# A change to a kernel

A Trainium2 kernel in raw Bass. Each change is traced through the code before it is run; then its result is given, and at the end why.

## The inputs

From the reference program:

~~~python
kernel_name = 'mk_conv_preact_d2_conv_nhwc64_f3f681'
_drawn_inputs = setup_inputs
def setup_inputs(seed: int = 0):
    np.random.seed(seed)
    _w = jnp.asarray
    def _rec_inputs():
        import jax
        import jax.numpy as jnp
        _gk = jax.random.key(seed)
        x = -0.000125 + 0.9999 * jax.random.normal(jax.random.fold_in(_gk, 1), (8, 256, 256, 64), jnp.float32)
        return x
    x = _rec_inputs()
    def _L0_conv_setup():
        import jax, jax.numpy as jnp
        import numpy as np
        N, R, C_IN, C_OUT, MODES = (8, 256, 64, 64, 16)
        key = jax.random.key(seed)
        k1, k2, k3, k4, k5 = jax.random.split(key, 5)
        std = 1.0 / (C_IN * C_OUT) * np.sqrt(2.0)
        return {'X': jax.random.normal(k1, (N, R, R, C_IN), dtype=jnp.float32), 'W_res': jax.random.normal(k2, (C_IN, C_OUT), dtype=jnp.float32) / np.sqrt(C_IN), 'b_res': jax.random.normal(k3, (C_OUT,), dtype=jnp.float32) * 0.01, 'fw0': jax.random.normal(k4, (C_IN, C_OUT, MODES, MODES, 2), dtype=jnp.float32) * std, 'fw1': jax.random.normal(k5, (C_IN, C_OUT, MODES, MODES, 2), dtype=jnp.float32) * std}
    _L0_conv_all = _L0_conv_setup()
    _L0_conv_in = {k: v for k, v in _L0_conv_all.items() if k in ('W_res', 'b_res', 'fw0', 'fw1', )}
    del _L0_conv_all
    def _L1_conv_setup():
        import jax, jax.numpy as jnp
        import numpy as np
        M0F, M0B, M1 = (16, 16, 17)
        key = jax.random.key(seed)
        k1, k2, k3 = jax.random.split(key, 3)
        X = jax.random.normal(k1, (16, 128, 128, 64), dtype=jnp.float32)
        kernel_re = jax.random.uniform(k2, (32, 17, 64, 64), dtype=jnp.float32)
        kernel_im = jax.random.uniform(k3, (32, 17, 64, 64), dtype=jnp.float32)
        return {'X': X, 'kernel_re': kernel_re, 'kernel_im': kernel_im}
    _L1_conv_all = _L1_conv_setup()
    _L1_conv_in = {k: v for k, v in _L1_conv_all.items() if k in ('kernel_re', 'kernel_im', )}
    del _L1_conv_all
    return {
        "x": x,
        "L0_conv_W_res": _L0_conv_in["W_res"],
        "L0_conv_b_res": _L0_conv_in["b_res"],
        "L0_conv_fw0": _L0_conv_in["fw0"],
        "L0_conv_fw1": _L0_conv_in["fw1"],
        "L1_conv_kernel_re": _L1_conv_in["kernel_re"],
        "L1_conv_kernel_im": _L1_conv_in["kernel_im"],
    }
def setup_inputs(seed=0):
    import zlib
    import numpy as np
    out = dict(_drawn_inputs(seed))
    spreads = {}
    factors = {'L0_conv_b_res': 8.0, 'L0_conv_fw0': 64.0, 'L0_conv_fw1': 64.0}
    for name, (base, spread) in spreads.items():
        noise = np.random.default_rng([zlib.crc32(name.encode()), seed]).standard_normal(out[name].shape)
        drawn = base * np.exp(spread * noise) if base else spread * noise
        out[name] = jnp.asarray(drawn.astype(out[name].dtype))
    for name, factor in factors.items():
        out[name] = (out[name] * factor).astype(out[name].dtype)
    return out
~~~

## The kernel

This version passes the check below. Parts that the changes do not touch are left out, as marked.

~~~python
from contextlib import ExitStack
import numpy as np
import concourse.bass as bass
from concourse import mybir
F32 = mybir.dt.float32
F32R = mybir.dt.float32r
ALU = mybir.AluOpType
ACT = mybir.ActivationFunctionType
AX = mybir.AxisListType
P = 128
B, H, W, C = 8, 256, 256, 64
J = W // P
JC = J * C
HALF = H // P
KX = 32
RI = 2
PIX = H * W
EPS = 1e-5
ROWS = 16
CHUNKS = H // ROWS
UNIT = CHUNKS // HALF
NCH = B * CHUNKS
BROWS = 4
BANKS = ROWS // BROWS
NB = BROWS * JC
SLOTS = 4
GC = 4
# ... lines 28 to 31 left out
        self.NG = groups
# ... lines 33 to 39 left out
        self.RR = C // (groups * GC)
# ... lines 41 to 43 left out
def tables():
# ... lines 45 to 53 left out
    for n, lay in enumerate((L0, L1)):
# ... lines 55 to 58 left out
        m = np.tile(np.where(ky == 0, 1.0, 2.0), 2) / PIX
# ... lines 60 to 68 left out
class Tiles:
    def __init__(self, nc, tag):
        self.nc, self.tag, self.stack = nc, tag, ExitStack()
    def __enter__(self):
        return self
    def __exit__(self, *a):
        return self.stack.__exit__(*a)
    def sb(self, name, shape, dt=F32):
        return self.stack.enter_context(self.nc.sbuf_tensor(f"{self.tag}_{name}", shape, dt))
    def ps(self, name, shape):
        return self.stack.enter_context(self.nc.psum_tensor(f"{self.tag}_{name}", shape, F32))
    def sem(self, name):
        return self.stack.enter_context(self.nc.semaphore(f"{self.tag}_{name}"))
    def sems(self, name, n):
        return [self.sem(f"{name}{i}") for i in range(n)]
def settle(eng, sem):
    eng.sem_inc(sem, 1)
def load_rows(eng, dst, src, sem):
    for h in range(0, ROWS, ROWS // 2):
        eng.dma_start(dst[:, h:h + ROWS // 2], src[:, h:h + ROWS // 2]).then_inc(sem, 16)
LOADED = 32
# ... lines 90 to 99 left out
            def _(sp):
                for dst, src in pairs:
                    sp.dma_start(dst[:], src).then_inc(loaded, 16)
                sp.wait_ge(hi_done, 1)
                for j in range(J):
                    sp.dma_start(k["wdiag"][j * C:(j + 1) * C, j * C:(j + 1) * C], d["W_res"]).then_inc(loaded, 16)
                sp.dma_start(k["wres"][:], d["W_res"]).then_inc(loaded, 16)
                sp.dma_start(k["bias"][:], d["b_res"].rearrange("(a c) -> a c", a=1).broadcast_to([B, C])).then_inc(loaded, 16)
                sp.wait_ge(loaded, 16 * (len(pairs) + J + 2))
            @block.vector
            def _(dve):
                nc.vector.memset(k["wdiag"][:], 0.0).then_inc(hi_done, 1)
                dve.wait_ge(loaded, 16 * (len(pairs) + J + 2))
                nc.vector.tensor_copy(hi0[:], raw[0][:]).then_inc(hi_done, 1)
                nc.vector.tensor_copy(k["inv_w1h"][:], raw[1][:]).then_inc(hi_done, 1)
                dve.wait_ge(hi_done, 3)
                nc.vector.tensor_copy(k["inv_w0"][0:C], raw[0][0:C]).then_inc(split, 1)
                nc.vector.tensor_tensor(k["inv_w0"][C:P], raw[0][C:P], hi0[C:P].bitcast(F32), ALU.subtract).then_inc(split, 1)
                nc.vector.tensor_tensor(k["inv_w1l"][:], raw[1][:], k["inv_w1h"][:].bitcast(F32), ALU.subtract).then_inc(split, 1)
def forward_w0(nc, lay, k, x_dram, t_dram, sq, fw_dram, fw_loaded):
    with Tiles(nc, "a") as t:
        x = t.sb("x", [P, SLOTS, ROWS, JC])
        q = t.sb("q", [P, 2, ROWS, JC])
        part = t.sb("part", [P, UNIT, C])
# ... lines 124 to 127 left out
        summed, copied, squared, reduced, final, tick = (t.sem(n) for n in names)
        PAIRS = SLOTS // 2
        N = NCH // SLOTS
        with nc.Block() as block:
            @block.sync
            def _(sp):
                with sp.Fori(0, N) as i:
                    for s in range(SLOTS):
                        if s % 2 == 0:
                            sp.wait_ge(summed, PAIRS * i + s // 2 + 1)
                            settle(sp, tick)
                            sp.wait_ge(squared, SLOTS * i + s + 2)
                        load_rows(sp, x[:, s], x_dram[SLOTS * i + s], loaded[s])
            @block.gpsimd
            def _(pool):
                with pool.Fori(0, N) as i:
                    for r in range(PAIRS):
                        pool.wait_ge(copied, PAIRS * i + r + 1 + 2)
                        for g in range(4):
                            pool.dma_start(t_dram[4 * (PAIRS * i + r) + g], ts[32 * g:32 * g + lay.KYR, r].rearrange("p (h c) -> p h c", c=C)).then_inc(stored[r], 16)
                for r in range(PAIRS):
                    pool.wait_ge(stored[r], 64 * N)
            @block.tensor
            def _(pe):
                pe.sem_inc(summed, PAIRS)
                with pe.Fori(0, N) as i:
                    for r in range(PAIRS):
                        for s in (2 * r, 2 * r + 1):
                            pe.wait_ge(loaded[s], LOADED * (i + 1))
                        pe.wait_ge(copied, PAIRS * i + r + 1)
                        for j in range(J):
                            for g in range(4):
                                s, h = 2 * r + g // 2, 8 * (g % 2)
                                mm = nc.tensor.matmul(tp[32 * g:32 * g + lay.KYR, r], k["fwd_w0"][:, j * lay.KYR:(j + 1) * lay.KYR],
                                                      x[:, s, h:h + 8, j * C:(j + 1) * C], start=(j == 0), stop=(j == J - 1))
                        mm.then_inc(summed, 1)
            @block.scalar
            def _(act):
                act.sem_inc(copied, PAIRS)
                act.sem_inc(squared, SLOTS)
                for half in range(2):
                    for o in range(0, C, C // 4):
                        cols = slice(o * L0.M, (o + C // 4) * L0.M)
                        act.dma_start(k["fw"][half * C:(half + 1) * C, cols], fw_dram[half][:, cols]).then_inc(fw_loaded, 16)
                with act.Fori(0, N) as i:
                    for s in range(SLOTS):
                        act.wait_ge(loaded[s], LOADED * (i + 1))
                        act.wait_ge(reduced, SLOTS * i + s + 1)
                        nc.scalar.activation(q[:, s % 2], x[:, s], ACT.Square).then_inc(squared, 1)
                        if s % 2:
                            r = s // 2
                            act.wait_ge(summed, PAIRS * i + r + 1 + PAIRS)
                            act.wait_ge(stored[r], 64 * i)
                            nc.scalar.activation(ts[:, r], tp[:, r], ACT.Copy).then_inc(copied, 1)
            @block.vector
            def _(dve):
                dve.sem_inc(reduced, 2)
                with dve.Fori(0, B * HALF) as u:
                    for s in range(UNIT):
                        dve.wait_ge(squared, UNIT * u + s + 1 + SLOTS)
                        if s == 0:
                            dve.wait_ge(final, u)
                        nc.vector.tensor_reduce(part[:, s], q[:, s % 2].rearrange("p h (j c) -> p c h j", j=J),
                                                AX.XY, ALU.add).then_inc(reduced, 1)
                    dve.wait_ge(reduced, UNIT * (u + 1) + 2)
                    nc.vector.tensor_reduce(sq[:, u], part[:].rearrange("p n c -> p c n"), AX.X, ALU.add).then_inc(final, 1)
def forward_h(nc, lay, tag, k, t_dram, xh_dram):
    with Tiles(nc, tag) as t:
        u = t.sb("u", [P, 2, HALF, lay.KYR * C])
        xs = t.sb("xs", [2 * KX, 2, lay.KY * C])
        NP = len(lay.pieces)
# ... lines 199 to 201 left out
        with nc.Block() as block:
            @block.sync
            def _(sp):
                with sp.Fori(0, B // 2) as i:
                    for s in range(2):
                        sp.wait_ge(summed, 2 * i + s + 1)
                        for half in range(HALF):
                            sp.dma_start(u[:, s, half], t_dram[HALF * (2 * i + s) + half]).then_inc(loaded[s], 16)
            @block.tensor
            def _(pe):
                pe.sem_inc(summed, 2)
                with pe.Fori(0, B // 2) as i:
                    for s in range(2):
                        pe.wait_ge(loaded[s], 16 * HALF * (i + 1))
                        pe.wait_ge(copied, 2 * i + s + 1)
                        for n, (a, e) in enumerate(lay.pieces):
                            for half in range(HALF):
                                for cs in range(2):
                                    tab = k["fwd_h"][:, (half * 2 + cs) * 2 * KX:(half * 2 + cs + 1) * 2 * KX]
                                    mm = nc.tensor.matmul(ps[0:2 * KX, s, n, 0:(e - a) * C], tab,
                                                          u[:, s, half, (cs * lay.KY + a) * C:(cs * lay.KY + e) * C],
                                                          start=(half == 0 and cs == 0), stop=(half == HALF - 1 and cs == 1))
                        mm.then_inc(summed, 1)
            @block.scalar
            def _(act):
                act.sem_inc(copied, 2)
                with act.Fori(0, B // 2) as i:
                    for s in range(2):
                        act.wait_ge(summed, 2 * i + s + 1 + 2)
                        act.wait_ge(stored[s], 16 * 4 * i)
                        for n, (a, e) in enumerate(lay.pieces):
                            last = nc.scalar.activation(xs[:, s, a * C:e * C], ps[0:2 * KX, s, n, 0:(e - a) * C], ACT.Copy)
                        last.then_inc(copied, 1)
            @block.gpsimd
            def _(pool):
                with pool.Fori(0, B // 2) as i:
                    for s in range(2):
                        pool.wait_ge(copied, 2 * i + s + 1 + 2)
                        for half in range(2):
                            for ri in range(RI):
                                row = ri * KX + half * KX // 2
                                pool.dma_start(xh_dram[half][ri][2 * i + s], xs[row:row + KX // 2, s]).then_inc(stored[s], 16)
                for s in range(2):
                    pool.wait_ge(stored[s], 16 * 4 * (B // 2))
def mix_modes(nc, lay, tag, k, sq, xh_dram, y_dram, weights):
    M, NQ, R, RM = lay.M, lay.NQ, lay.R, lay.RM
    Q2 = 2
    NT = NQ // Q2
    LOOP = (R - 1) // 2
    YS = 4
    with Tiles(nc, tag) as t:
# ... lines 253 to 259 left out
        py = t.ps("py", [P, 2, 512])
        names = ("xl", "statistic_mm", "statistic", "turned", "scaled", "dc", "staged", "mixed", "copied", "zeroed", "ready", "tick")
        S = {n: t.sem(n) for n in names}
# ... lines 263 to 265 left out
        with nc.Block() as block:
            @block.sync
            def _(sp):
                for half in range(2):
                    sp.dma_start(xl[:, :, half], xh_dram[half]).then_inc(S["xl"], 16)
                wt.sync(sp)
            @block.gpsimd
            def _(pool):
                def store(r, z, n):
                    pool.wait_ge(S["ready"], r + 1)
                    for half in range(2):
                        for g in range(4):
                            pool.dma_start(y_dram[half * 4 + g][r], ys[32 * g:32 * g + RI * B, z, half]).then_inc(stored[z], 16)
                with pool.Fori(0, R // YS) as i:
                    for z in range(YS):
                        store(YS * i + z, z, i)
                for r in range(R // YS * YS, R):
                    store(r, r % YS, r // YS)
                for z in range(YS):
                    pool.wait_ge(stored[z], 16 * 8 * len(range(z, R, YS)))
            @block.tensor
            def _(pe):
                pe.sem_inc(S["mixed"], 1)
                pe.wait_ge(S["xl"], 32)
                def turn(q):
                    return nc.tensor.transpose(pt[:, (q // Q2) % 2, (q % Q2) * P:(q % Q2 + 1) * P],
                                               xl[:, q].rearrange("p a c -> p (a c)"), k["ident"][:])
                def mix_round(r, z):
                    wt.tensor(pe, r, z)
                    pe.wait_ge(S["staged"], r + 1)
                    pe.wait_ge(S["copied"], r)
                    settle(pe, S["tick"])
                    for m in range(RM):
                        for part in range(2):
                            for g in range(4):
                                for half in range(2):
                                    rows = slice(half * C, half * C + C)
                                    out = py[32 * g:32 * g + RI * B, half, (z * RM + m) * C:(z * RM + m + 1) * C]
                                    lhs = xr[rows, z, g, m, 1 - part:3 - part]
                                    mm = nc.tensor.matmul(out, lhs, wt.rhs(half, g, m, part, z), start=(part == 0),
                                                          stop=(part == 1), skip_group_check=True)
                    mm.then_inc(S["mixed"], 1)
                pe.wait_ge(S["zeroed"], 1)
                for b in range(B):
                    for half in range(HALF):
                        nc.tensor.matmul(py[0:C, 0, b:b + 1], sq[:, HALF * b + half], k["ones"][:, 0:1], start=(half == 0),
                                         stop=(half == HALF - 1), skip_group_check=True)
                for q in range(Q2):
                    turn(q).then_inc(S["turned"], 1)
                pe.wait_ge(S["statistic"], 2)
                nc.tensor.matmul(py[:, 1, 0:2 * B], k["pairs"][:], st[0:C, DC:SSQ + 1], start=True, stop=True,
                                 skip_group_check=True).then_inc(S["statistic_mm"], 1)
                if lay is L0:
                    pe.wait_ge(S["statistic"], 9)
                    nc.tensor.matmul(py[0:B, 1, 128:128 + C], st[0:C, SHIFT], k["wres"][:], start=True, stop=True,
                                     skip_group_check=True).then_inc(S["statistic_mm"], 1)
                for n in range(1, NT):
                    if n >= 2:
                        pe.wait_ge(S["scaled"], n - 1)
                    for q in range(Q2 * n, Q2 * n + Q2):
                        turn(q).then_inc(S["turned"], 1)
                wt.tensor_start(pe)
                with pe.Fori(0, LOOP) as i:
                    for z in range(2):
                        wt.tensor_next(pe, 2 * i + z + 1, 1 - z, i + z)
                        mix_round(2 * i + z, z)
                for r in range(2 * LOOP, R):
                    if r + 1 < R:
                        wt.tensor_next(pe, r + 1, (r + 1) % 2, (r + 1) // 2)
                    mix_round(r, r % 2)
            @block.scalar
            def _(act):
                act.wait_ge(S["statistic"], 6)
                nc.scalar.activation(st[:, SD], st[:, VAR], ACT.Sqrt).then_inc(S["statistic"], 1)
                wt.scalar(act)
            @block.vector
            def _(dve):
                nc.vector.memset(py[:], 0.0).then_inc(S["zeroed"], 1)
                dve.wait_ge(S["turned"], Q2)
                first = pt[:, 0, 0:P].rearrange("p (r b m) -> p r b m", r=RI, b=B)
                nc.vector.tensor_copy(st[0:C, DC], first[0:C, 0, :, 0]).then_inc(S["statistic"], 1)
                nc.vector.tensor_copy(st[0:C, SSQ], py[0:C, 0, 0:B]).then_inc(S["statistic"], 1)
                dve.wait_ge(S["statistic_mm"], 1)
                n = 1.0 / (2 * PIX)
                nc.vector.tensor_scalar(st[:, MEAN], py[:, 1, 0:B], n, None, ALU.mult).then_inc(S["statistic"], 1)
                nc.vector.tensor_scalar(st[:, EX2], py[:, 1, B:2 * B], n, EPS, ALU.mult, ALU.add).then_inc(S["statistic"], 1)
                dve.wait_ge(S["statistic"], 4)
                nc.vector.tensor_tensor(st[:, MSQ], st[:, MEAN], st[:, MEAN], ALU.mult).then_inc(S["statistic"], 1)
# ... lines 354 to 363 left out
                for n in range(NT):
                    dve.wait_ge(S["turned"], Q2 * (n + 1))
                    for q in range(Q2):
                        for ri in range(RI):
                            src = pt[:, n % 2, q * P:(q + 1) * P].rearrange("p (r b m) -> p r m b", r=RI, b=B)[:, ri]
                            last = nc.vector.tensor_tensor(by_q[:, Q2 * n + q, ri], src, scale, ALU.mult)
                    last.then_inc(S["scaled"], 1)
                dve.wait_ge(S["scaled"], NT)
                dve.wait_ge(S["statistic"], 10)
# ... lines 373 to 383 left out
                def stage(r, z):
                    for m in range(RM):
                        nc.vector.tensor_copy(xr[:, z, :, m, 1:3].rearrange("p g s b -> p g (s b)"), by_round[:, r, :, m])
                        last = nc.vector.tensor_scalar(xr[:, z, :, m, 0], by_round[:, r, :, m, B:2 * B], -1.0, None, ALU.mult)
                    last.then_inc(S["staged"], 1)
                def copy_out(r, z, y, n):
                    dve.wait_ge(S["mixed"], r + 2)
# ... lines 391 to 401 left out
                def round_(r, z, y, n):
                    if not (isinstance(r, int) and r + 1 >= R):
                        dve.wait_ge(S["mixed"], r + 1)
                        stage(r + 1, 1 - z)
                    copy_out(r, z, y, n)
# ... lines 407 to 409 left out
                FULL = (R - 1) // YS
# ... lines 411 to 413 left out
                for r in range(YS * FULL, R):
                    round_(r, r % 2, r % YS, r // YS)
def each_round(eng, lay, body):
    with eng.Fori(0, lay.R // 2) as i:
        for z in range(2):
            body(2 * i + z, z)
    if lay.R % 2:
        body(lay.R - 1, 0)
class weights0:
    def __init__(self, nc, lay, t, k, S):
        self.nc, self.lay, self.k, self.S = nc, lay, k, S
        self.w = t.sb("w", [P, 2, 4 * lay.RM, RI * C])
        self.packed = t.sem("w_packed")
    def sync(self, sp):
        pass
    def tensor_start(self, pe):
        pass
    def tensor_next(self, pe, r, z, n):
        pass
    def tensor(self, pe, r, z):
        pe.wait_ge(self.packed, r + 1)
    def scalar(self, act):
        lay = self.lay
        act.wait_ge(self.k["fw_loaded"], 16 * 8)
        by_round = self.k["fw"][:].rearrange("p (o g r x) -> p r g x o", o=C, g=4, r=lay.R)
        def body(r, z):
            act.wait_ge(self.S["mixed"], r)
            dst = self.w[:, z].rearrange("p (g m) (i o) -> p g (m i) o", g=4, i=RI)
            self.nc.scalar.activation(dst, by_round[:, r], ACT.Copy).then_inc(self.packed, 1)
        each_round(act, lay, body)
    def rhs(self, half, g, m, part, z):
        return self.w[half * C:half * C + C, z, g * self.lay.RM + m, part * C:part * C + C]
class weights1:
    def __init__(self, nc, lay, t, k, S):
        self.nc, self.lay, self.k, self.S = nc, lay, k, S
        self.raw = t.sb("raw", [P, 2, 4 * lay.RM, 2, C])
        self.w = t.sb("w", [P, 2, 4 * lay.RM, P])
        self.ps = t.ps("pw", [P, 4, 512])
        self.loaded = t.sems("w_loaded", 2)
        self.turned, self.copied = t.sem("w_turned"), t.sem("w_copied")
    def sync(self, sp):
        def body(r, z):
            sp.wait_ge(self.turned, 4 * r)
            for ri in range(RI):
                for half in range(2):
                    for g in range(4):
                        sp.dma_start(self.raw[ri * C:(ri + 1) * C, z, 4 * g:4 * g + 4, half],
                                     self.k["kernel"][ri][half * 4 + g][r]).then_inc(self.loaded[z], 16)
        each_round(sp, self.lay, body)
    def tensor_start(self, pe):
        pe.sem_inc(self.turned, 4)
        self.tensor_next(pe, 0, 0, 0)
    def tensor_next(self, pe, r, z, n):
        pe.wait_ge(self.loaded[z], 256 * (n + 1))
        for b in range(4):
            pe.wait_ge(self.copied, 4 * r + b + 1)
            for q in range(4 * b, 4 * b + 4):
                mm = self.nc.tensor.transpose(self.ps[:, b, (q % 4) * P:(q % 4 + 1) * P], self.raw[:, z, q].rearrange("p a c -> p (a c)"), self.k["ident"][:])
            mm.then_inc(self.turned, 1)
    def tensor(self, pe, r, z):
        pe.wait_ge(self.copied, 4 * r + 8)
    def scalar(self, act):
        act.sem_inc(self.copied, 4)
        def body(r, z):
            act.wait_ge(self.S["mixed"], r)
            for b in range(4):
                act.wait_ge(self.turned, 4 * r + b + 5)
                self.nc.scalar.activation(self.w[:, z, 4 * b:4 * b + 4].rearrange("p q c -> p (q c)"), self.ps[:, b],
                                          ACT.Copy).then_inc(self.copied, 1)
        each_round(act, self.lay, body)
    def rhs(self, half, g, m, part, z):
        return self.w[half * C:half * C + C, z, g * self.lay.RM + m, part * C:part * C + C]
class InverseH:
    def __init__(self, nc, lay, t, k, y_dram):
        self.nc, self.lay, self.k, self.y_dram = nc, lay, k, y_dram
        self.gap = lay.LO > lay.KYR
        self.y = t.sb("y", [RI * KX, 2, lay.KY, C])
        self.g = t.sb("g", [P, 2, P, C], F32R)
        self.tab = t.sb("tab", [RI * KX, P])
        self.ps = t.ps("pg", [P, 512])
        self.loaded, self.ready = t.sem("y_loaded"), t.sem("y_ready")
        self.summed, self.hi, self.lo, self.zeroed = (t.sem("g_" + n) for n in ("summed", "hi", "lo", "zeroed"))
        self.doubled = t.sems("g_doubled", 2)
        self.tick, self.tick_sp = t.sem("g_tick"), t.sem("g_tick_sp")
    def load(self, sp, b, v):
        sp.wait_ge(self.summed, self.lay.RR * v + 1)
        settle(sp, self.tick_sp)
        sp.wait_ge(self.ready, 2 * v + 1)
        for cs in range(2):
            for ri in range(RI):
                src = self.y_dram[ri if cs == 0 else 1 - ri][b]
                sp.dma_start(self.y[ri * KX:(ri + 1) * KX, cs].rearrange("p k c -> p (k c)"), src).then_inc(self.loaded, 16)
    def start_tensor(self, pe):
        pe.sem_inc(self.summed, 1)
    def start_vector(self, dve):
        dve.sem_inc(self.lo, 1)
        dve.sem_inc(self.ready, 1)
        if self.gap:
            self.nc.vector.memset(self.g[:].bitcast(F32), 0.0).then_inc(self.zeroed, 1)
    def prepare(self, dve, v, half):
        dve.wait_ge(self.summed, self.lay.RR * v + 1)
        self.nc.vector.tensor_copy(self.tab[:], self.k["inv_h"][:, half * P:(half + 1) * P] if isinstance(half, int)
                                   else self.k["inv_h"][:].rearrange("p (a h) -> p a h", a=HALF)[:, half]).then_inc(self.ready, 1)
        dve.wait_ge(self.loaded, 64 * (v + 1))
        self.nc.vector.tensor_scalar(self.y[0:KX, 1], self.y[0:KX, 1], -1.0, None, ALU.mult).then_inc(self.ready, 1)
    def tensor(self, pe, r, v):
        lay = self.lay
        pe.wait_ge(self.ready, 2 * v + 3)
        pe.wait_ge(self.lo, lay.NG * (lay.RR * v + r) + 1)
        settle(pe, self.tick)
        for cc in range(GC):
            for g in range(lay.NG):
                c = (g * lay.RR + r) * GC + cc
                mm = self.nc.tensor.matmul(self.ps[lay.GP * g:lay.GP * g + lay.KYR, cc * P:(cc + 1) * P],
                                           self.y[:, :, :, c].rearrange("p s k -> p (s k)"), self.tab[:],
                                           start=True, stop=True, skip_group_check=True)
        mm.then_inc(self.summed, 1)
    def piece(self, r, g):
        lay = self.lay
        c = (g * lay.RR + r) * GC
        return self.ps[lay.GP * g:lay.GP * g + lay.KYR].rearrange("p (c h) -> p h c", h=P), slice(c, c + GC)
    def high(self, act, r, g, v, slot):
        lay = self.lay
        if g == 0:
            if self.gap:
                act.wait_ge(self.zeroed, 1)
            act.wait_ge(self.summed, lay.RR * v + r + 2)
        src, cols = self.piece(r, g)
        self.nc.scalar.activation(self.g[0:lay.KYR, slot, :, cols], src, ACT.Copy).then_inc(self.hi, 1)
    def low(self, dve, r, g, v, slot):
        lay = self.lay
        dve.wait_ge(self.hi, lay.NG * (lay.RR * v + r) + g + 1)
        src, cols = self.piece(r, g)
        self.nc.vector.tensor_tensor(self.g[lay.LO:lay.LO + lay.KYR, slot, :, cols], src,
                                     self.g[0:lay.KYR, slot, :, cols].bitcast(F32), ALU.subtract).then_inc(self.lo, 1)
    def complete(self, eng, v):
        eng.wait_ge(self.lo, self.lay.NG * self.lay.RR * (v + 1) + 1)
    def double(self, sp, v, slot):
        self.complete(sp, v)
        rows = 2 * self.lay.LO
        sp.dma_start(self.g[rows:2 * rows, slot].rearrange("p h c -> p (h c)").bitcast(F32),
                     self.g[0:rows, slot].rearrange("p h c -> p (h c)").bitcast(F32)).then_inc(self.doubled[slot], 16)
    def inverse_w1(self, tab, z, slot, row):
        out = z.rearrange("p (h j c) -> p j h c", j=J, c=C)
        for j in range(J):
            mm = self.nc.tensor.matmul(out[:, j], tab[:, j * P:(j + 1) * P], self.g[:, slot, row:row + BROWS],
                                       start=(j == 0), stop=True, skip_group_check=True)
        return mm
    def inverse_w(self, tables, z, slot, row):
        lay = self.lay
        out = z.rearrange("p (h j c) -> p j h c", j=J, c=C)
        for n, tab in enumerate(tables):
            for j in range(J):
                mm = self.nc.tensor.matmul(out[:, j], tab[:, j * P:(j + 1) * P], self.g[0:lay.K, slot, row:row + BROWS],
                                           start=(n == 0 and j == 0), stop=(n == 1), skip_group_check=True)
        return mm
def pixels0(nc, lay, k, x_dram, y_dram, x1_dram, t_dram, sq):
    NU = B * HALF
    STEPS = UNIT * BANKS
    HR = ROWS // 2
    with Tiles(nc, "b") as t:
# ... lines 575 to 578 left out
        part = t.sb("part", [P, 2 * UNIT, C])
        ts = t.sb("ts", [P, 2, 512])
        pt = t.ps("pt", [P, 2, NB])
        z = t.ps("z", [P, BANKS, NB])
        tp = t.ps("tp", [P, 512])
        G = InverseH(nc, lay, t, k, y_dram)
        loaded, x1_stored, t_stored = t.sems("loaded", SLOTS), t.sems("x1_stored", SLOTS), t.sems("t_stored", 2)
        names = ("turned", "turned_copied", "pixels", "silu", "added", "summed", "t_copied", "squared", "reduced", "final")
        turned, turned_copied, pixels, silu, added, summed, t_copied, squared, reduced, final = (t.sem(n) for n in names)
        APART = lay.NG + 2
        sums_at = {2 + APART * r: r for r in range(lay.RR)}
        high_at = {2 + APART * r + 1 + g: (r, g) for r in range(lay.RR) for g in range(lay.NG)}
        low_at = {2 + APART * r + 2 + g: (r, g) for r in range(lay.RR) for g in range(lay.NG)}
        DOUBLE_AT = UNIT - 1
        assert max(low_at) < BANKS * DOUBLE_AT
        def units(eng, body):
            with eng.Fori(0, NU - 1) as u:
                body(u, False)
            body(NU - 1, True)
        with nc.Block() as block:
            @block.sync
            def _(sp):
                for s in range(SLOTS):
                    sp.sem_inc(x1_stored[s], 16)
                for s in range(2):
                    sp.sem_inc(t_stored[s], 32)
                def x1_store(n, s):
                    sp.wait_ge(added, 2 * (n + 1))
                    sp.dma_start(x1_dram[n], x1[:, s % SLOTS].rearrange("p h c -> p (h c)")).then_inc(x1_stored[s % SLOTS], 16)
                def t_store(n, s):
                    sp.wait_ge(t_copied, n + 2)
                    for g in range(2):
                        sp.dma_start(t_dram[2 * n + g], ts[C * g:C * g + L1.KYR, s % 2].rearrange("p (h c) -> p h c", c=C)).then_inc(t_stored[s % 2], 16)
                def unit(u, slot, first, last):
                    if not last:
                        G.load(sp, (u + 1) // HALF, u + 1)
                    for s in range(UNIT):
                        n = UNIT * u + s
                        if not (first and s == 0):
                            sp.wait_ge(added, 2 * n)
                        if not (last and s + 3 >= UNIT):
                            load_rows(sp, x[:, (s + 3) % SLOTS], x_dram[n + 3], loaded[(s + 3) % SLOTS])
                        if not (first and s < 1):
                            x1_store(n - 1, s + SLOTS - 1)
                        if not (first and s < 2):
                            t_store(n - 2, s)
                        if s == DOUBLE_AT and not last:
                            G.double(sp, u + 1, slot)
                G.load(sp, 0, 0)
                for s in range(SLOTS - 1):
                    load_rows(sp, x[:, s], x_dram[s], loaded[s])
                G.double(sp, 0, 0)
                unit(0, 1, True, False)
                with sp.Fori(0, (NU - 2) // 2) as i:
                    unit(2 * i + 1, 0, False, False)
                    unit(2 * i + 2, 1, False, False)
                unit(NU - 1, 0, False, True)
                x1_store(NCH - 1, SLOTS - 1)
                t_store(NCH - 2, 0)
                t_store(NCH - 1, 1)
                for s in range(SLOTS):
                    sp.wait_ge(x1_stored[s], 16 * (NCH // SLOTS + 1))
                for s in range(2):
                    sp.wait_ge(t_stored[s], 32 * (NCH // 2 + 1))
            @block.tensor
            def _(pe):
                pe.sem_inc(summed, SLOTS)
                G.start_tensor(pe)
                for r in range(lay.RR):
                    G.tensor(pe, r, 0)
                def turn(u, i):
                    s, m = i // BANKS, i % BANKS
                    if m == 0:
                        pe.wait_ge(loaded[s % SLOTS], LOADED * (2 * u + s // SLOTS + 1))
                    for h in range(BROWS):
                        tr = nc.tensor.transpose(pt[:, m % 2, h * P:(h + 1) * P], x[:, s % SLOTS, BROWS * m + h], k["ident"][:])
                    tr.then_inc(turned, 1)
                def forward(u, s):
                    n = UNIT * u + s
                    pe.wait_ge(added, 2 * n + 2)
                    pe.wait_ge(t_copied, n + 1)
                    for j in range(J):
                        for g in range(2):
                            mm = nc.tensor.matmul(tp[C * g:C * g + L1.KYR], k["fwd_w1"][:, j * L1.KYR:(j + 1) * L1.KYR],
                                                  x1[:, s % SLOTS, 8 * g:8 * g + 8, j * C:(j + 1) * C], start=(j == 0), stop=(j == J - 1))
                    mm.then_inc(summed, 1)
                def body(u, slot, last):
                    turn(u, 0)
                    pe.wait_ge(G.doubled[slot], 16 * (u // 2 + 1))
                    for i in range(STEPS):
                        s, m = i // BANKS, i % BANKS
                        bank = STEPS * u + i
                        if i + 1 < STEPS:
                            turn(u, i + 1)
                        pe.wait_ge(silu, bank + 1)
                        G.inverse_w1(k["inv_w0"], z[:, m], slot, ROWS * s + BROWS * m)
                        pe.wait_ge(turned_copied, bank + 1)
                        for h in range(BROWS):
                            cols = slice(h * P, (h + 1) * P)
                            mm = nc.tensor.matmul(z[:, m, cols], xt[:, m % 2, cols], k["wscaled"][:, u // HALF],
                                                  start=False, stop=True, skip_group_check=True)
                        mm.then_inc(pixels, 1)
                        if m == 2 and s:
                            forward(u, s - 1)
                        if i in sums_at and not last:
                            G.tensor(pe, sums_at[i], u + 1)
                    forward(u, UNIT - 1)
                with pe.Fori(0, (NU - 2) // 2) as i:
                    body(2 * i, 0, False)
                    body(2 * i + 1, 1, False)
                body(NU - 2, 0, False)
                body(NU - 1, 1, True)
            @block.scalar
            def _(act):
                act.sem_inc(silu, BANKS)
                act.sem_inc(t_copied, 1)
                act.sem_inc(squared, 2 * SLOTS)
                for r in range(lay.RR):
                    for g in range(lay.NG):
                        G.high(act, r, g, 0, 0)
                def square(u, s, half):
                    n = 2 * (UNIT * u + s) + half
                    act.wait_ge(added, n + 1)
                    act.wait_ge(reduced, n + 1)
                    nc.scalar.activation(q[:, half], x1[:, s % SLOTS, HR * half:HR * (half + 1)], ACT.Square).then_inc(squared, 1)
                def t_copy(u, s):
                    act.wait_ge(summed, UNIT * u + s + 1 + SLOTS)
                    act.wait_ge(t_stored[s % 2], 32 * (UNIT // 2) * u + 32 * (s // 2) + 32)
                    for g in range(2):
                        rows = slice(C * g, C * g + L1.KYR)
                        last = nc.scalar.activation(ts[rows, s % 2], tp[rows], ACT.Copy)
                    last.then_inc(t_copied, 1)
                def body(u, last):
                    for i in range(STEPS):
                        s, m = i // BANKS, i % BANKS
                        n = UNIT * u + s
                        act.wait_ge(pixels, STEPS * u + i + 1)
                        if m == 0:
                            act.wait_ge(summed, n + 1)
                            act.wait_ge(squared, 2 * n + 2)
                            act.wait_ge(x1_stored[s % SLOTS], 32 * u + 16 * (s // SLOTS) + 16)
                        nc.scalar.activation(x1[:, s % SLOTS, BROWS * m:BROWS * (m + 1)].rearrange("p h c -> p (h c)"),
                                             z[:, m], ACT.Silu).then_inc(silu, 1)
                        if i in high_at and not last:
                            G.high(act, *high_at[i], u + 1, (u + 1) % 2)
                        if s and m in (0, 2):
                            square(u, s - 1, m // 2)
                        if s and m == 3:
                            t_copy(u, s - 1)
                    square(u, UNIT - 1, 0)
                    square(u, UNIT - 1, 1)
                    t_copy(u, UNIT - 1)
                units(act, body)
            @block.gpsimd
            def _(pool):
                with pool.Fori(0, NU) as u:
                    for s in range(UNIT):
                        for half in range(2):
                            rows = slice(HR * half, HR * (half + 1))
                            pool.wait_ge(silu, BANKS * (UNIT * u + s + 1) + 2 * (half + 1))
                            nc.gpsimd.tensor_tensor(x1[:, s % SLOTS, rows], x1[:, s % SLOTS, rows], x[:, s % SLOTS, rows],
                                                    ALU.add).then_inc(added, 1)
            @block.vector
            def _(dve):
                dve.sem_inc(reduced, 2)
                dve.sem_inc(final, 1)
                G.start_vector(dve)
                G.prepare(dve, 0, 0)
                for r in range(lay.RR):
                    for g in range(lay.NG):
                        G.low(dve, r, g, 0, 0)
                def reduce(u, s, half):
                    if s == 0 and half == 0:
                        dve.wait_ge(final, u + 1)
                    dve.wait_ge(squared, 2 * (UNIT * u + s) + half + 1 + 2 * SLOTS)
                    nc.vector.tensor_reduce(part[:, 2 * s + half], q[:, half].rearrange("p h (j c) -> p c h j", j=J),
                                            AX.XY, ALU.add).then_inc(reduced, 1)
                def body(u, last):
                    for i in range(STEPS):
                        s, m = i // BANKS, i % BANKS
                        dve.wait_ge(turned, STEPS * u + i + 1)
                        nc.vector.tensor_copy(xt[:, m % 2], pt[:, m % 2]).then_inc(turned_copied, 1)
                        if i == 0 and not last:
                            G.prepare(dve, u + 1, (u + 1) % HALF)
                        if i in low_at and not last:
                            G.low(dve, *low_at[i], u + 1, (u + 1) % 2)
                        if s and m == 1:
                            reduce(u, s - 1, 0)
                        if s and m == 3:
                            reduce(u, s - 1, 1)
                    reduce(u, UNIT - 1, 0)
                    reduce(u, UNIT - 1, 1)
                    dve.wait_ge(reduced, 2 * UNIT * (u + 1) + 2)
                    nc.vector.tensor_reduce(sq[:, u], part[:].rearrange("p n c -> p c n"), AX.X, ALU.add).then_inc(final, 1)
                units(dve, body)
def pixels1(nc, lay, k, x1_dram, y_dram, out_dram):
    DEEP = UNIT
    with Tiles(nc, "p") as t:
        x = t.sb("x", [P, DEEP, ROWS, JC])
        z = t.ps("z", [P, 4, NB])
        G = InverseH(nc, lay, t, k, y_dram)
        loaded, stored = t.sems("loaded", DEEP), t.sems("stored", DEEP)
        spectral, added = t.sem("spectral"), t.sem("added")
        tabs = (k["inv_w1h"], k["inv_w1l"])
        NU = B * HALF
        STEPS = UNIT * BANKS
        APART = lay.NG + 1
        sums_at = {1 + APART * r: r for r in range(lay.RR)}
        high_at = {1 + APART * r + g: (r, g) for r in range(lay.RR) for g in range(lay.NG)}
        low_at = {2 + APART * r + g: (r, g) for r in range(lay.RR) for g in range(lay.NG)}
        assert max(low_at) < STEPS
        def units(eng, body):
            with eng.Fori(0, NU - 1) as u:
                body(u, False)
            body(NU - 1, True)
        with nc.Block() as block:
            @block.sync
            def _(sp):
                def body(u, last):
                    for s in range(DEEP):
                        sp.wait_ge(stored[s], 16 * (u + 1))
                        sp.dma_start(x[:, s].rearrange("p h c -> p (h c)"), x1_dram[UNIT * u + s]).then_inc(loaded[s], 16)
                        if s == 0 and not last:
                            G.load(sp, (u + 1) // HALF, u + 1)
                G.load(sp, 0, 0)
                units(sp, body)
            @block.tensor
            def _(pe):
                G.start_tensor(pe)
                for r in range(lay.RR):
                    G.tensor(pe, r, 0)
                def body(u, last):
                    G.complete(pe, u)
                    for i in range(STEPS):
                        pe.wait_ge(added, STEPS * u + i + 1)
                        G.inverse_w(tabs, z[:, i % BANKS], u % 2, BROWS * i).then_inc(spectral, 1)
                        if i in sums_at and not last:
                            G.tensor(pe, sums_at[i], u + 1)
                units(pe, body)
            @block.vector
            def _(dve):
                dve.sem_inc(added, BANKS)
                G.start_vector(dve)
                G.prepare(dve, 0, 0)
                for r in range(lay.RR):
                    for g in range(lay.NG):
                        G.low(dve, r, g, 0, 0)
                def body(u, last):
                    for i in range(STEPS):
                        s, m = i // BANKS, i % BANKS
                        if m == 0:
                            dve.wait_ge(loaded[s], 16 * u + 16)
                        dve.wait_ge(spectral, STEPS * u + i + 1)
                        rows = x[:, s, BROWS * m:BROWS * (m + 1)].rearrange("p h c -> p (h c)")
                        nc.vector.tensor_tensor(rows, rows, z[:, m], ALU.add).then_inc(added, 1)
                        if i == 0 and not last:
                            G.prepare(dve, u + 1, (u + 1) % HALF)
                        if i in low_at and not last:
                            G.low(dve, *low_at[i], u + 1, (u + 1) % 2)
                units(dve, body)
            @block.scalar
            def _(act):
                for s in range(DEEP):
                    act.sem_inc(stored[s], 16)
                for r in range(lay.RR):
                    for g in range(lay.NG):
                        G.high(act, r, g, 0, 0)
                def body(u, last):
                    for i in range(STEPS):
                        s, m = i // BANKS, i % BANKS
                        if i in high_at and not last:
                            G.high(act, *high_at[i], u + 1, (u + 1) % 2)
                        if m == BANKS - 1:
                            act.wait_ge(added, STEPS * u + i + 1 + BANKS)
                            act.dma_start(out_dram[UNIT * u + s], x[:, s]).then_inc(stored[s], 16)
                units(act, body)
                for s in range(DEEP):
                    act.wait_ge(stored[s], 16 * (NU + 1))
def build(nc, d, out):
    def scratch(name, shape):
        return nc.dram_tensor(name, shape, F32, kind="Internal").ap()
# ... lines 860 to 876 left out
        for n, lay in enumerate((L0, L1)):
# ... lines 878 to 882 left out
        sq = t.sb("sq", [P, B * HALF, C])
# ... lines 884 to 897 left out
def kernel(x, L0_conv_W_res, L0_conv_b_res, L0_conv_fw0, L0_conv_fw1, L1_conv_kernel_re, L1_conv_kernel_im):
# ... lines 899 to 905 left out
    for n, a in arrays.items():
        maps[f"in_{n}"] = a
        d[n] = nc.dram_tensor(f"in_{n}", a.shape, mybir.dt.from_np(a.dtype), kind="ExternalInput").ap()
    out = nc.dram_tensor("out", (B, H, W, C), F32, kind="ExternalOutput").ap()
# ... lines 910 to 913 left out
~~~

## The check

Each version is built for the chip and then run in the instruction-level simulator with its race detector on. The run must end, and the outputs must be finite and agree with the reference within bounds. A version can fail by a data race, a semaphore race, a deadlock, NaN or inf, wrong values, a read of memory that it has not written, or a refusal by the build. The simulator fills memory that was never written with NaN and refuses most reads of bytes that still belong to an earlier tile.

## Change 1, to the kernel above

~~~diff
--- before.py
+++ after.py
@@ -588,13 +588,22 @@
         APART = lay.NG + 2
         sums_at = {2 + APART * r: r for r in range(lay.RR)}
         high_at = {2 + APART * r + 1 + g: (r, g) for r in range(lay.RR) for g in range(lay.NG)}
-        low_at = {2 + APART * r + 2 + g: (r, g) for r in range(lay.RR) for g in range(lay.NG)}
+        low_at = {2 + APART * r + 4 + g: (r, g) for r in range(lay.RR) for g in range(lay.NG)}
+        AFTER = {"forward": 6, "square0": 4, "square1": 6, "t_copy": 7, "reduce0": 7, "reduce1": 9}
         DOUBLE_AT = UNIT - 1
         assert max(low_at) < BANKS * DOUBLE_AT
         def units(eng, body):
-            with eng.Fori(0, NU - 1) as u:
-                body(u, False)
-            body(NU - 1, True)
+            body(0, True, False)
+            with eng.Fori(1, NU - 1) as u:
+                body(u, False, False)
+            body(NU - 1, False, True)
+        def at(step, first):
+            due = {}
+            for kind, when in AFTER.items():
+                s, rest = divmod(step - when, BANKS)
+                if rest == 0 and s < UNIT and not (first and s < 0):
+                    due[kind] = s
+            return due
         with nc.Block() as block:
             @block.sync
             def _(sp):
@@ -614,6 +623,8 @@
                         G.load(sp, (u + 1) // HALF, u + 1)
                     for s in range(UNIT):
                         n = UNIT * u + s
+                        if s == DOUBLE_AT and not last:
+                            G.double(sp, u + 1, slot)
                         if not (first and s == 0):
                             sp.wait_ge(added, 2 * n)
                         if not (last and s + 3 >= UNIT):
@@ -622,8 +633,6 @@
                             x1_store(n - 1, s + SLOTS - 1)
                         if not (first and s < 2):
                             t_store(n - 2, s)
-                        if s == DOUBLE_AT and not last:
-                            G.double(sp, u + 1, slot)
                 G.load(sp, 0, 0)
                 for s in range(SLOTS - 1):
                     load_rows(sp, x[:, s], x_dram[s], loaded[s])
@@ -662,14 +671,13 @@
                             mm = nc.tensor.matmul(tp[C * g:C * g + L1.KYR], k["fwd_w1"][:, j * L1.KYR:(j + 1) * L1.KYR],
                                                   x1[:, s % SLOTS, 8 * g:8 * g + 8, j * C:(j + 1) * C], start=(j == 0), stop=(j == J - 1))
                     mm.then_inc(summed, 1)
-                def body(u, slot, last):
-                    turn(u, 0)
+                def body(u, slot, first, last):
                     pe.wait_ge(G.doubled[slot], 16 * (u // 2 + 1))
                     for i in range(STEPS):
                         s, m = i // BANKS, i % BANKS
                         bank = STEPS * u + i
-                        if i + 1 < STEPS:
-                            turn(u, i + 1)
+                        if not (last and i + 1 == STEPS):
+                            turn(u + (i + 1) // STEPS, (i + 1) % STEPS)
                         pe.wait_ge(silu, bank + 1)
                         G.inverse_w1(k["inv_w0"], z[:, m], slot, ROWS * s + BROWS * m)
                         pe.wait_ge(turned_copied, bank + 1)
@@ -678,16 +686,18 @@
                             mm = nc.tensor.matmul(z[:, m, cols], xt[:, m % 2, cols], k["wscaled"][:, u // HALF],
                                                   start=False, stop=True, skip_group_check=True)
                         mm.then_inc(pixels, 1)
-                        if m == 2 and s:
-                            forward(u, s - 1)
+                        due = at(i, first)
+                        if "forward" in due:
+                            forward(u, due["forward"])
                         if i in sums_at and not last:
                             G.tensor(pe, sums_at[i], u + 1)
-                    forward(u, UNIT - 1)
+                turn(0, 0)
+                body(0, 0, True, False)
                 with pe.Fori(0, (NU - 2) // 2) as i:
-                    body(2 * i, 0, False)
-                    body(2 * i + 1, 1, False)
-                body(NU - 2, 0, False)
-                body(NU - 1, 1, True)
+                    body(2 * i + 1, 1, False, False)
+                    body(2 * i + 2, 0, False, False)
+                body(NU - 1, 1, False, True)
+                forward(NU - 1, UNIT - 1)
             @block.scalar
             def _(act):
                 act.sem_inc(silu, BANKS)
@@ -708,7 +718,7 @@
                         rows = slice(C * g, C * g + L1.KYR)
                         last = nc.scalar.activation(ts[rows, s % 2], tp[rows], ACT.Copy)
                     last.then_inc(t_copied, 1)
-                def body(u, last):
+                def body(u, first, last):
                     for i in range(STEPS):
                         s, m = i // BANKS, i % BANKS
                         n = UNIT * u + s
@@ -721,14 +731,16 @@
                                              z[:, m], ACT.Silu).then_inc(silu, 1)
                         if i in high_at and not last:
                             G.high(act, *high_at[i], u + 1, (u + 1) % 2)
-                        if s and m in (0, 2):
-                            square(u, s - 1, m // 2)
-                        if s and m == 3:
-                            t_copy(u, s - 1)
-                    square(u, UNIT - 1, 0)
-                    square(u, UNIT - 1, 1)
-                    t_copy(u, UNIT - 1)
+                        due = at(i, first)
+                        for half in range(2):
+                            if f"square{half}" in due:
+                                square(u, due[f"square{half}"], half)
+                        if "t_copy" in due:
+                            t_copy(u, due["t_copy"])
                 units(act, body)
+                square(NU - 1, UNIT - 1, 0)
+                square(NU - 1, UNIT - 1, 1)
+                t_copy(NU - 1, UNIT - 1)
             @block.gpsimd
             def _(pool):
                 with pool.Fori(0, NU) as u:
@@ -751,9 +763,12 @@
                     if s == 0 and half == 0:
                         dve.wait_ge(final, u + 1)
                     dve.wait_ge(squared, 2 * (UNIT * u + s) + half + 1 + 2 * SLOTS)
-                    nc.vector.tensor_reduce(part[:, 2 * s + half], q[:, half].rearrange("p h (j c) -> p c h j", j=J),
+                    nc.vector.tensor_reduce(part[:, 2 * (s % UNIT) + half], q[:, half].rearrange("p h (j c) -> p c h j", j=J),
                                             AX.XY, ALU.add).then_inc(reduced, 1)
-                def body(u, last):
+                def finish(u):
+                    dve.wait_ge(reduced, 2 * UNIT * (u + 1) + 2)
+                    nc.vector.tensor_reduce(sq[:, u], part[:].rearrange("p n c -> p c n"), AX.X, ALU.add).then_inc(final, 1)
+                def body(u, first, last):
                     for i in range(STEPS):
                         s, m = i // BANKS, i % BANKS
                         dve.wait_ge(turned, STEPS * u + i + 1)
@@ -762,15 +777,16 @@
                             G.prepare(dve, u + 1, (u + 1) % HALF)
                         if i in low_at and not last:
                             G.low(dve, *low_at[i], u + 1, (u + 1) % 2)
-                        if s and m == 1:
-                            reduce(u, s - 1, 0)
-                        if s and m == 3:
-                            reduce(u, s - 1, 1)
-                    reduce(u, UNIT - 1, 0)
-                    reduce(u, UNIT - 1, 1)
-                    dve.wait_ge(reduced, 2 * UNIT * (u + 1) + 2)
-                    nc.vector.tensor_reduce(sq[:, u], part[:].rearrange("p n c -> p c n"), AX.X, ALU.add).then_inc(final, 1)
+                        due = at(i, first)
+                        for half in range(2):
+                            if f"reduce{half}" in due:
+                                reduce(u, due[f"reduce{half}"], half)
+                                if half and due["reduce1"] < 0:
+                                    finish(u - 1)
                 units(dve, body)
+                reduce(NU - 1, UNIT - 1, 0)
+                reduce(NU - 1, UNIT - 1, 1)
+                finish(NU - 1)
 def pixels1(nc, lay, k, x1_dram, y_dram, out_dram):
     DEEP = UNIT
     with Tiles(nc, "p") as t:
~~~

### Trace

1. The hunks, in order.
 - `low_at` moves two steps later. `AFTER` and `at()` are new. pixels0's `units` peels unit 0 and passes `first`.
 - SP: `G.double` goes ahead of the `added` wait at s = 7. This touches `g` rows, `lo` and `doubled[slot]`.
 - PE: `turn` of the next unit's step 0 happens inside the current unit (`pt`, `loaded`, `turned`). `forward` is placed by `at`, and the Fori is re-paired.
 - ACT: `square` and `t_copy` are placed by `at` (`q`, `ts`, `tp`; `squared`, `t_copied`). A tail covers the last chunk.
 - DVE: `part` is indexed by `s % UNIT`. `finish(u)` holds the `sq` reduction, `reduce` is placed by `at`, and a tail is added (`reduced`, `final`).

2. Constants. UNIT = 8, BANKS = 4, STEPS = 32, NU = 16. `RR = C // (groups * GC)` makes NG·RR = 16. The old assertion `max(low_at) < 28` passed. NG = 4 and RR = 4 give 2+18+2+3 = 25, while NG = 2 and RR = 8 would give 33. So NG is 4. The new maximum is 27, still under 28, and the build assertion holds.

3. Can the later `low` deadlock against `G.tensor`? PE reaches `G.tensor(r)` at step 2+6r and waits `lo` for all of r-1. The last of those is `low(r-1, 3)` at DVE step 6r+3. DVE needs `turned` for step 6r+3. PE issued `turn(u + (i + 1) // STEPS, (i + 1) % STEPS)` at the head of step 6r+2, before that wait. The matching `high(r-1, 3)` is at ACT step 6r, whose `pixels` count of 6r+1 is already complete. The margin is exactly one turn, and it closes.

4. Can the moved `G.double` stall SP for ever? At s = 7 of unit 0 it waits `lo` >= 4·4·2+1 = 33, met at DVE step 27. Step 27 lies in chunk 6, and chunk 6 was loaded at s = 3. Chunk 6 in ACT needs `x1_stored[2]` for chunk 2, stored at s = 3. Nothing up to step 27 needs the store or load that now comes after the double. The slot written is the other one from the slot PE reads, so this closes.

5. PE order. The slots are body(0,0), then bodies 1..14 in pairs with slots 1,0, then body(15,1). That matches u % 2, and `16 * (u // 2 + 1)` gives 16 for units 0 and 1, 32 for 2 and 3. `turn(1, 0)` at step 31 of unit 0 waits `loaded[0]` >= 32·3 = 96. The third load of slot 0 is chunk 8, issued at SP s = 5, so the wait can be met. `pt[:, 0]` was last filled for step 30, and PE waited `turned_copied` for that step before it.

6. `at` for the first unit.
 - Forward has offset 6, so s = 0..6 at steps 6..30.
 - square0 has offset 4, at steps 4..28. square1 has offset 6, at steps 6..30.
 - t_copy and reduce0 have offset 7, at steps 7..31, s = 0..6.
 - reduce1 has offset 9, at steps 9..29, which is only s = 0..5.
 With `first` set, negative s is dropped. Is unit 0 live? square1(s) at 4s+6 waits for reduce1(s-1) at DVE step 4s+5. square0(s) at 4s+4 waits for reduce0(s-1) at 4s+3. forward(s) at 4s+6 waits for t_copy(s-1) at ACT step 4s+3, which in turn needs forward(s-1) at 4s+2. All are met.

7. Unit 1, non-first. For offsets 4, 6 and 7, steps 0, 2 and 3 give s = -1, that is chunk 7 of the previous unit. The x1 slot is -1 % 4 = 3 = 7 % 4, n = 8·1-1 = 7, and `ts` slot -1 % 2 = 1. In `t_copy` the wait is 128·1 + 32·(-1 // 2) + 32 = 128, equal to unit 0's value for s = 7, namely 96+32. The index arithmetic is sound.

8. reduce1 at unit 1. Step 1 gives divmod(1-9, 4) = divmod(-8, 4) = (-2, 0). The rest is 0, -2 < UNIT and `first` is False, so `due["reduce1"]` = -2. Step 5 gives divmod(-4, 4) = (-1, 0), so s = -1. Two negative values occur, not one. What does `if half and due["reduce1"] < 0: finish(u - 1)` do with s = -2?

9. Count `reduced` there. DVE seeds it with `dve.sem_inc(reduced, 2)`. Unit 0 issued reduce0 for s = 0..6 (7) and reduce1 for s = 0..5 (6). Step 1 of unit 1 first calls `reduce(1, -2, 1)`, waiting `squared` >= 2·(8-2)+1+1+8 = 22. square1(6), at ACT step 30, raises `squared` to 8+14 = 22, so that passes and adds 1. The total is 2+7+6+1 = 16.

10. Then `finish(0)` executes `dve.wait_ge(reduced, 2 * UNIT * (u + 1) + 2)` = 18. The missing two increments are `reduce(1, -1, 0)` at step 3 and `reduce(1, -1, 1)` at step 5. Both come later in DVE's own program, behind this wait. No other engine increments `reduced`; ACT only waits on it. DVE stops at 16 against 18 on every schedule.

11. Consequence for the others: PE at step 2 of unit 1 waits `turned_copied` 35, DVE has given 34, and PE stops. ACT, GpSimd and SP follow. Nothing can free DVE.

12. The tail, briefly. In unit 15 reduce1 reaches s = 5, and the tail issues only `reduce(NU - 1, UNIT - 1, 0)` and `(…, 1)`. Chunk 6's second half is never reduced, so `finish(NU - 1)` would also lack an increment (257 against 258). This second fault lies behind the first.

13. Remaining race questions before the hang. `part` in unit 0 is written at 2s+half by DVE alone. `q[:, half]` is guarded both ways by `reduced` and `squared`. `tp` is guarded by `t_copied` and `summed`. `xt[:, (i+1) % 2]` is rewritten only after `turned` for step i+1, which PE issues after the matmuls of step i-1; by the Trainium skill's TensorE page matmuls complete in program order. No earlier race is found.

14. Weighing. The wait for 18 at unit 1 step 1 is certain and comes first. The missing reduce at the end is a second count fault of the same kind, never reached. The new `low` placement and the moved double are sound. The forecast is a deadlock in pixels0 on the DVE queue. Parts of `Layer.__init__` and `build` are left out, but NG and RR do not enter the failing count.

Verdict before the run: it deadlocks (chance of passing: 2 in 100).

### Result

The version deadlocked.

~~~text
DeadlockException: Deadlock detected!
simulate(): machine quiescent with 23 timeline(s) still parked — deadlock:
  Core 0: DVE waits for an instruction of its own.
  The program has branches, so an instruction said to be still to come may never run.
  Core 0: DVE is stuck at I-10238 (FusedRegOps, just before kernel.py:770): b_reduced (Sem167) is 16 and must be >= 18. DVE I-6054 (TensorReduce, kernel.py:766) adds 1 on each pass of its loop, and DVE is stuck in that loop at I-10238; 33 more instructions would add to it.
  Core 0: ACT is stuck at I-5135 (Activation, kernel.py:730): b_pixels (Sem161) is 34 and must be >= 35. PE I-3104 (Matmult, kernel.py:686) adds 1 on each pass of its loop, and PE is stuck in that loop at I-3129; 95 more instructions would add to it.
  Core 0: SP is stuck at I-10082 (FusedR
~~~

## Trying a fix

Steps 8 to 10 hold: `b_reduced` 16 against 18 is `finish(0)` called at s = -2, before both increments for s = -1. `finish` must follow s = -1 only. Step 12's tail slip needs chunk 6's second `reduce` first.

~~~diff
--- before.py
+++ after.py
@@ -782,7 +782,8 @@
                             if f"reduce{half}" in due:
                                 reduce(u, due[f"reduce{half}"], half)
-                                if half and due["reduce1"] < 0:
+                                if half and due["reduce1"] == -1:
                                     finish(u - 1)
                 units(dve, body)
+                reduce(NU - 1, UNIT - 2, 1)
                 reduce(NU - 1, UNIT - 1, 0)
                 reduce(NU - 1, UNIT - 1, 1)
~~~

`finish(u - 1)` now runs at step 5 with `reduced` at 16u + 2, exactly its wait, and raises `final` before `reduce(u, 0, 0)` at step 7 needs it. The tail issues the three outstanding reductions in count order and reaches 258. `part` is read once per unit, complete. No tile grows. The remaining risk is a hidden fault in the code at unit boundaries, where the `x1`, `q` and `ts` counts were recounted and close. Chance of passing: 90 in 100.

The patched version passed the check.

The run confirms that both edits together end the hang, and every unit now ends; the patched version was not run on a chip. The patch cures the fault: each `finish` waits for increments that stand earlier in DVE's program. The change's placement of the deferred work stays. Neither edit was run alone, so the tail fault of step 12 rests on the count.

## Why change 1 failed

The rule that decides the case comes from the code: one engine's program cannot pass a wait that only its own later instructions can meet. Before the change, a unit's sixteen reductions all stood in that unit's body ahead of its closing wait, so DVE always met its own count. A chip would hang too; the Trainium skill's page on debugging hangs lists an unsatisfiable set of semaphore waits as a usual cause.

The trace in hindsight. The forecast of the deadlock was right, and steps 8 to 10 decided it. Step 11's stop of PE fits `b_pixels` standing at 34. Step 2's "So NG is 4" leans on left-out lines: it tests only 2 and 4, and the old assertion alone would also admit 8 groups (2+10+2+7 = 21). The failing count does not use it. The failing run reached only unit 1. The pass of the patched version also bears out, for the later units, the liveness and placement that the trace found sound.

To carry over. When work is deferred across a loop boundary by a step offset, list every wrapped index for each kind, and check that the closing wait fires only after the last of them and that the tail issues every one left over.
